# A change to a kernel

A Trainium2 kernel in raw Bass. Each change is traced through the code before it is run; then its result is given, and at the end why.

## The inputs

From the reference program:

~~~python
kernel_name = 'mk_adj_preln_d2_adj_r2_2d1a14'
~~~

The reference program's inputs, by name, type and shape:

~~~text
x: float32 [2048, 512]
adj: float32 [2048, 2048]
L0_gnn_W_seq: float32 [512, 512]
L0_gnn_a1: float32 [32]
L0_gnn_a2: float32 [32]
L0_gnn_W_out: float32 [512, 512]
L0_gnn_b_out: float32 [512]
L1_gnn_W: float32 [8, 512, 64]
L1_gnn_a1: float32 [8, 64]
L1_gnn_a2: float32 [8, 64]
L1_gnn_W1: float32 [256, 512]
L1_gnn_b1: float32 [256]
L1_gnn_W2: float32 [128, 256]
L1_gnn_b2: float32 [128]
L1_gnn_W3: float32 [256, 128]
L1_gnn_b3: float32 [256]
L1_gnn_W4: float32 [512, 256]
L1_gnn_b4: float32 [512]
~~~

## The kernel

This version passes the check below. Parts that the changes do not touch are left out, as marked.

~~~python
import concourse.bass as bass
from concourse import mybir
from contextlib import ExitStack
fp32 = mybir.dt.float32
fp32r = mybir.dt.float32r
bf16 = mybir.dt.bfloat16
fp8 = mybir.dt.float8e4
u8 = mybir.dt.uint8
i8 = mybir.dt.int8
u16 = mybir.dt.uint16
ALU = mybir.AluOpType
ACT = mybir.ActivationFunctionType
AX = mybir.AxisListType
RMAX = bass.bass_isa.ReduceOp.max
P = 128
N = 2048
F = 512
NT = N // P
KT = F // P
HALF = N // 2
CH = 4
NC = NT // CH
ONE8 = 56
S2 = 16
SC = 32
# ... lines 26 to 28 left out
def rows(it, n=P):
    return slice(it * n, (it + 1) * n) if isinstance(it, int) else bass.ds(it * n, n)
# ... lines 31 to 45 left out
def split_matmul(nc, out, left, right):
    n = len(left)
    for k in range(n):
# ... lines 49 to 51 left out
        last = nc.tensor.matmul(out, ll, rh, start=False, stop=(k == n - 1))
    return last
def score_matmul(nc, out, left, wa_parts):
    n = len(left)
    for k in range(n):
        high = (out[:, 0:2 * SC], left[k][0], wa_parts[:, k, :, :].rearrange("p a c -> p (a c)"))
        low = (out[:, 0:SC], left[k][1], wa_parts[:, k, 0, :])
        for at, stationary, moving in ((high, low) if k < n - 1 else (low, high)):
            last = nc.tensor.matmul(at, stationary, moving, start=(k == 0 and at is high[0]),
                                    stop=(k == n - 1 and at is high[0]))
# ... lines 62 to 68 stand in the diff
    PAIRS = H // 2
# ... lines 70 to 81 stand in the diff
    waits_over = sem(tag + "_waits_over")
    act_compared = sem(tag + "_act_compared")
    dve_compared = sem(tag + "_dve_compared")
    first_compared = sem(tag + "_first_compared")
    extra_compared = sem(tag + "_extra_compared")
    t_ready = sem(tag + "_t_ready")
    u_ready = sem(tag + "_u_ready")
    weighted = sem(tag + "_weighted")
    parts_ready = sem(tag + "_parts_ready")
    chunk_done = sem(tag + "_chunk_done")
    group_done = sem(tag + "_group_done")
    group_free = sem(tag + "_group_free")
# ... lines 94 to 102 left out
    s1_begun = sem(tag + "_s1_begun")
    if mean is not None:
        z_ready = sem(tag + "_z_ready")
        exp_ready = sem(tag + "_exp_ready")
        elu_ready = sem(tag + "_elu_ready")
        mean_summed = sem(tag + "_mean_summed")
        mean_ready = sem(tag + "_mean_ready")
# ... lines 110 to 120 stand in the diff
            def load(h, b):
                sp.dma_start(s1[:, b, :], s1_rows[h:h + 1, :].rearrange("a n -> (a n)").partition_broadcast(P)
                             if isinstance(h, int) else
                             s1_rows[bass.ds(h, 1), :].rearrange("a n -> (a n)").partition_broadcast(P)
                             ).then_inc(s1_loaded[b], 16)
            per = P // SC
            view = s1_rows.rearrange("c (g l p) -> l c g p", l=per, p=P)
            sp.wait_ge(s_rows_ready, 1)
            for t in range(per):
# ... lines 130 to 144 stand in the diff
        @block.gpsimd
        def _(pool):
            nc.gpsimd.memset(gm[:, H:H + 1], LIFT).then_inc(lifted, 1)
            if mean is not None:
                nc.gpsimd.memset(mean_w, 1.0 / N).then_inc(lifted, 1)
            pool.wait_ge(neg_ready, 1)
            nc.gpsimd.partition_all_reduce(g[:, :], gm[:, 0:H], P, RMAX).then_inc(max_ready, 1)
        @block.scalar
        def _(act):
# ... lines 154 to 160 stand in the diff
            act.activation(bd[:, 0, :, :], sh[:, :, :], ACT.Exp, bias=lift).then_inc(exps, 1)
            act.activation(bd[:, 1, :, :], sh[:, :, :], ACT.Exp, scale=SLOPE).then_inc(exps, 1)
            act.wait_ge(shifted, 3)
            act.activation(ratio[:, :, :], zr[:, :, :], ACT.Exp, scale=SLOPE - 1.0, bias=lift).then_inc(exps, 1)
            act.wait_ge(neg_ready, 2)
            def exp_output(h, part=None):
# ... lines 167 to 204 stand in the diff
        @block.vector
        def _(dve):
            def split_values(m, b, steps):
                h = 2 * m + b
                w = parts[:, b, 0:2 * NT, :, :]
                for c in steps:
                    if c == 0:
                        src = v[:, :, h * D1:(h + 1) * D1] if isinstance(h, int) else v[:, :, bass.ds(h * D1, D1)]
                        f = bd[:, :, :, h:h + 1] if isinstance(h, int) else bd[:, :, :, bass.ds(h, 1)]
                        nc.vector.tensor_tensor(w[:, :, :, 0].rearrange("p (x t) d -> p x t d", x=2),
                                                src.unsqueeze(1).to_broadcast([P, 2, NT, D1]),
                                                f.to_broadcast([P, 2, NT, D1]), ALU.mult).then_inc(weighted, 1)
                    elif c < 3:
                        dve.wait_ge(weighted, WEIGHT_STEPS * h + c)
                        nc.vector.tensor_tensor(w[:, :, :, c], w[:, :, :, c - 1], w.bitcast(bf16)[:, :, :, 2 * c - 1],
                                                ALU.subtract).then_inc(weighted, 1)
# ... lines 221 to 252 stand in the diff
                    dve.wait_ge(first_compared, na)
                    ne = sum(jt < (c + 1) * CH for jt in first_dve_tiles)
# ... lines 255 to 279 stand in the diff
                hs = slice(h, h + 1) if isinstance(h, int) else bass.ds(h, 1)
                vs = slice(h * D, h * D + D) if isinstance(h, int) else bass.ds(h * D, D)
                its = part_tiles(part)
# ... lines 283 to 289 stand in the diff
                    dve.wait_ge(post, STEPS * turn + 1)
                    nc.vector.tensor_tensor(sums[:, its, 0:D1], sums[:, its, 0:D1], sums[:, its, D1:2 * D1],
                                            ALU.add).then_inc(post, 1)
                if 2 in steps:
                    dve.wait_ge(post, STEPS * turn + 2)
                    nc.vector.reciprocal(sums[:, its, D1:D1 + 1], sums[:, its, D:D1]).then_inc(post, 1)
                    if mean is not None:
                        nc.vector.tensor_tensor(sums[:, its, D1 + 1:2 * D1],
                                                mean[:, vs].unsqueeze(1).to_broadcast([P, nt, D]),
                                                e_col[:, its].unsqueeze(2).to_broadcast([P, nt, D]),
                                                ALU.mult).then_inc(z_ready, 1)
                        dve.wait_ge(post, STEPS * turn + 3)
                        nc.vector.tensor_tensor(sums[:, its, D1:D1 + 1], sums[:, its, D1:D1 + 1],
                                                one_minus_e[:, its].unsqueeze(2), ALU.mult).then_inc(z_ready, 1)
                if 3 in steps:
                    by = sums[:, its, D1:D1 + 1].to_broadcast([P, nt, D])
                    if mean is None:
                        dve.wait_ge(post, STEPS * turn + 3)
                        nc.vector.tensor_tensor(v[:, its, vs], sums[:, its, 0:D], by, ALU.mult).then_inc(post, 1)
                        return
                    dve.wait_ge(z_ready, 4 * turn + 2)
                    nc.vector.tensor_tensor(sums[:, its, 0:D], sums[:, its, 0:D], by, ALU.mult).then_inc(z_ready, 1)
                    dve.wait_ge(z_ready, 4 * turn + 3)
                    nc.vector.tensor_tensor(sums[:, its, 0:D], sums[:, its, 0:D], sums[:, its, D1 + 1:2 * D1],
                                            ALU.add).then_inc(z_ready, 1)
            def elu(m, b, part=None):
# ... lines 316 to 318 left out
                turn = h + 1 if part == 1 else h
                dve.wait_ge(exp_ready, turn + 1)
                nc.vector.tensor_scalar(sums[:, its, D1 + 1:2 * D1], sums[:, its, D1 + 1:2 * D1], 1.0, -1.0, ALU.min,
                                        ALU.add).then_inc(elu_ready, 1)
                dve.wait_ge(elu_ready, 2 * turn + 1)
# ... lines 324 to 377 stand in the diff
            if e_col is not None:
                nc.vector.tensor_scalar(one_minus_e[:, :], e_col[:, :], -1.0, 1.0, ALU.mult,
                                        ALU.add).then_inc(neg_ready, 1)
# ... lines 381 to 387 stand in the diff
            nc.vector.tensor_tensor(zr[:, :, :], sc[:, :, 0:H], gb, ALU.add).then_inc(shifted, 1)
            dve.wait_ge(shifted, 2)
# ... lines 390 to 413 stand in the diff
                                           sc[:, per * gq:per * gq + per, :].rearrange("p t c -> p (t c)"),
                                           ident[:, :])
# ... lines 416 to 423 stand in the diff
                pe.wait_ge(lifted, 2)
                pe.wait_ge(s_rows_ready, 1)
                for jt in range(NT):
                    last = nc.tensor.matmul(ps[:, 0, :], mean_w,
                                            v[:, jt, :].rearrange("p (h d) -> p h d", d=D1)[:, :, 0:D],
                                            start=(jt == 0), stop=(jt == NT - 1))
# ... lines 430 to 472 stand in the diff
    dve.wait_ge(stats_ready, t + 1)
    dve.sem_inc(stats_seen, 1)
    nc.vector.bn_aggr(mv[:, b, :], stats[:, b, :]).then_inc(mean_ready, 1)
    dve.wait_ge(mean_ready, t + 1)
    nc.vector.tensor_scalar(var_eps[:, b, :], mv[:, b, 1:2], EPS, None, ALU.add).then_inc(var_ready, 1)
def attention_vectors(nc, tag, H, D, HA, w, w_parts, a_bc, prod, wa, wa_parts, sem, loads):
# ... lines 479 to 485 left out
    def load(eng, w_dram, a_dram):
        for kt in range(KT):
            eng.dma_start(w[:, kt, :].rearrange("p (h d) -> p h d", d=D), w_dram[kt]).then_inc(loaded, 16)
        for a, src in enumerate(a_dram):
            eng.dma_start(a_bc[:, a, :], src.partition_broadcast(P)).then_inc(loaded, 16)
    def product(eng, a, k0, k1):
        vec = a_bc[:, a, :].rearrange("p (h d) -> p h d", d=D)
        n = k1 - k0
        if n == 1:
            vec = vec.to_broadcast([P, H, D]) if HA == 1 else vec
            at, by = prod[:, KT * a + k0, :], w[:, k0, :]
            at, by = (ap.rearrange("p (h d) -> p h d", d=D) for ap in (at, by))
        else:
            vec = vec.unsqueeze(1).to_broadcast([P, n, H, D])
            at, by = prod[:, KT * a + k0:KT * a + k1, :], w[:, k0:k1, :]
            at, by = (ap.rearrange("p k (h d) -> p k h d", d=D) for ap in (at, by))
# ... lines 502 to 508 left out
    def act_part(act):
        if loads:
            act.wait_ge(loaded, 16 * PARTS)
        act.activation(w_parts[0][:, :, :], w[:, :, :], ACT.Copy).then_inc(high, 1)
# ... lines 513 to 536 left out
def first_transform(nc, tag, x_dram, adj_dram, w_dram, a_dram, v, mask, e_col, w, w_parts, a_bc, prod, wa, wa_parts,
                    xs, adj, adj_b, ident_b, deg, xn, h_parts, stats, mv, var_eps, half, rstd, sc, ident, ps, sem):
    H, D = 16, 32
    D1 = D + 1
    load_w, pool_w, act_w, dve_w, dve_wa2, dve_wa1, w_split = attention_vectors(
        nc, tag, H, D, 1, w, w_parts, a_bc, prod, wa, wa_parts, sem, loads=True)
# ... lines 543 to 564 left out
    with nc.Block() as block:
        @block.sync
        def _(sp):
            def step(s, k):
                if has_tile(s):
                    wait_from(sp, xn_ready, s - 3)
                    sp.dma_start(xs[:, k % 4, :], x_dram[rows(s), :]).then_inc(x_loaded[k % 4], 16)
                    wait_from(sp, deg_ready, s - 3)
                    sp.dma_start(adj[:, k % 4, :], adj_dram[rows(s), :]).then_inc(adj_loaded[k % 4], 16)
# ... lines 574 to 577 left out
        def _(pool):
            nc.gpsimd.memset(half[:, 0:1], -0.5).then_inc(const, 1)
            nc.gpsimd.memset(ident[:, :], 0.0).then_inc(const, 1)
# ... lines 581 to 584 left out
            nc.gpsimd.tensor_copy(ident_b[:, :], ident[:, :]).then_inc(const, 1)
            nc.gpsimd.memset(vh[:, :, :, D:D1], 1.0).then_inc(const, 1)
# ... lines 587 to 596 left out
        def _(act):
            def copy_mask(t, q):
                act.wait_ge(adj_turned, 2 * t + q + 1)
                act.activation(mask[:, 8 * q:8 * q + 8, rows(t)],
                               ps[:, 7, :].bitcast(bf16).rearrange("p (j i) -> p j i", i=P),
                               ACT.Copy, scale=float(ONE8)).then_inc(mask_act, 1)
            def step(s, k):
# ... lines 604 to 619 left out
                if has_tile(s - 2):
# ... lines 621 to 624 left out
                    act.activation(dst, ps[:, 2 + k % 2, :].rearrange("p (h d) -> p h d", d=D),
                                   ACT.Copy).then_inc(v_out, 1)
# ... lines 627 to 668 left out
        def _(pe):
            pe.wait_ge(const, 5)
            def turn_adj(t, k, q):
# ... lines 672 to 674 left out
                for j in range(8):
                    last = nc.tensor.transpose(ps[:, 6 + q, :].bitcast(bf16)[:, rows(j)],
                                               adj_b[:, k % 2, rows(8 * q + j)], ident_b[:, :])
                last.then_inc(adj_turned, 1)
            def step(s, k):
                if has_tile(s - 1):
# ... lines 681 to 683 left out
                    for kt in range(KT):
                        last = nc.tensor.transpose(ps[:, b, rows(kt)], xn[:, b, rows(kt)], ident[:, :])
# ... lines 686 to 702 left out
def middle(nc, tag, x_dram, x2_dram, v, out_w, out_parts, out_b, w, w_parts, a_bc, prod, wa, wa_parts, vt, a_parts,
           z, e, xs, xn, h_parts, stats, mv, var_eps, half, rstd, sc, v2, ident, ps, sem):
    H, D = 8, 64
    D1 = D + 1
    _, pool_w, act_w, dve_w, dve_wa2, dve_wa1, w_split = attention_vectors(
        nc, tag, H, D, H, w, w_parts, a_bc, prod, wa, wa_parts, sem, loads=False)
# ... lines 709 to 736 left out
    with nc.Block() as block:
# ... lines 738 to 855 left out
        def _(pe):
            def step(s, k):
                if has_tile(s):
                    pe.wait_ge(staged, s + 1)
                    wait_from(pe, a_low, s)
                    for kt in range(KT):
                        last = nc.tensor.transpose(ps[:, 0, rows(kt)], vt[:, k % 2, rows(kt)], ident[:, :])
# ... lines 863 to 873 left out
                if has_tile(s - 3):
# ... lines 875 to 877 left out
                    for kt in range(KT):
                        last = nc.tensor.transpose(ps[:, 1, rows(kt)], xn[:, b, rows(kt)], ident[:, :])
# ... lines 880 to 893 left out
def mlp(nc, tag, x, x2_dram, out, raw, wT, b_rows, b_col, b4, v, enc_parts, o, o_parts, ident,
        ps, sem):
    CT = 4
# ... lines 897 to 911 left out
    W1, W2, W3, W4 = 0, 1024, 1280, 1536
# ... lines 913 to 931 left out
    with nc.Block() as block:
        @block.sync
        def _(sp):
# ... lines 935 to 938 left out
            for c in range(4):
                sp.wait_ge(y_ready, CT * (c + 1))
                sp.dma_start(out[c * 512:(c + 1) * 512, :].rearrange("(t p) f -> p t f", p=P),
                             x[:, 4 * c:4 * c + 4, :]).then_inc(stored, 16)
            sp.wait_ge(stored, 64)
        @block.gpsimd
        def _(pool):
            for c in range(4):
                pool.wait_ge(x_loaded[c], 16)
                nc.gpsimd.tensor_tensor(x[:, CT * c:CT * c + CT, :], x[:, CT * c:CT * c + CT, :],
                                        b4[:, :].unsqueeze(1).to_broadcast([P, CT, F]), ALU.add).then_inc(xb_ready, 1)
        @block.scalar
        def _(act):
            def enc(it):
# ... lines 953 to 955 left out
                act.activation(enc_parts[0][:, it // CT % 2, :, rows(it % CT)],
                               ps[:, it % 2, :].rearrange("p (k i) -> p k i", i=P), ACT.Copy).then_inc(enc_high, 1)
# ... lines 958 to 969 left out
            for k in range(5):
                act.wait_ge(w_turned, k + 2)
                act.activation(wH[:, rows(k, F)], ps[:, 2 + k, :], ACT.Copy).then_inc(w_high, 1)
# ... lines 973 to 977 left out
        def _(dve):
            def enc(it):
                dve.wait_ge(enc_high, it + 1)
                at = (slice(None), it // CT % 2, slice(None), rows(it % CT))
                nc.vector.tensor_tensor(enc_parts[1][at], ps[:, it % 2, :].rearrange("p (k i) -> p k i", i=P),
                                        enc_parts[0][at].bitcast(fp32), ALU.subtract).then_inc(enc_low, 1)
# ... lines 984 to 1004 left out
        def _(pe):
            def enc(it):
                if it >= 2:
                    pe.wait_ge(enc_low, it - 1)
                for k in range(KT):
                    last = nc.tensor.transpose(ps[:, it % 2, rows(k)], v[:, it, rows(k)], ident[:, :])
                last.then_inc(turned, 1)
# ... lines 1012 to 1029 left out
            def fourth(it):
# ... lines 1031 to 1036 left out
                split_matmul(nc, ps[:, BANK4[it % 2], :],
                             [(o_parts[2][0][:, k, rows(it % CT)], o_parts[2][1][:, k, rows(it % CT)])
                              for k in range(2)],
                             [w_at(W4 + 512 * k, F) for k in range(2)]).then_inc(l4, 1)
            for it in (0, 1):
                enc(it)
            nc.tensor.transpose(ps[:, 7, 0:5], b_rows[:, :], ident[0:5, 0:5]).then_inc(w_turned, 1)
# ... lines 1044 to 1047 left out
            for n, (to, at) in enumerate(blocks):
                last = nc.tensor.transpose(ps[:, 2 + to // F, to % F:to % F + P], raw[:, at:at + P], ident[:, :])
                if n % 4 == 3:
                    last.then_inc(w_turned, 1)
# ... lines 1052 to 1054 left out
def build(nc, x, adj, w_seq, a1_0, a2_0, w_out, b_out, w_1, a1_1, a2_1, w1, b1, w2, b2, w3, b3, w4, b4, out):
    with ExitStack() as ctx:
# ... lines 1057 to 1061 left out
        s1_rows = [nc.dram_tensor(f"s1_rows{n}", [h, N], fp32, kind="Internal").ap() for n, h in enumerate((16, 8))]
        x2_dram = nc.dram_tensor("x2", [N, F], fp32, kind="Internal").ap()
        ps = ctx.enter_context(nc.psum_tensor("ps", [P, 8, F], fp32))
        mask = keep("mask", [P, NT, N], u8)
        v = keep("v", [P, NT, 16 * 33])
        ident = keep("ident", [P, P])
        e_col = keep("e_col", [P, NT])
        half = keep("half", [P, 2])
        v0, v1 = v[:, :, 0:16 * 33], v[:, :, 0:8 * 65]
        sc = keep("sc", [P, NT, SC])
        mean = sc[:, :, :].rearrange("p t c -> p (t c)")
        s1 = keep("s1", [P, 2, N])
        raw = s1[:, :, :].rearrange("p b n -> p (b n)")
        raw, b_rows, b4_all = raw[:, 0:2560], raw[0:5, 2560:2560 + P], raw[:, 3072:3072 + F]
        late = [(raw[:, 0:1024].rearrange("p (o k) -> p o k", k=512), w1.rearrange("(o p) k -> p o k", p=P)),
# ... lines 1077 to 1081 left out
        def transform_parts(own):
            return dict(
                w_parts=[own(f"w{n}", [P, KT, F], fp32r) for n in range(2)],
                prod=own("prod", [P, 2 * KT, F]), wa=own("wa", [P, KT, SC]),
                wa_parts=own("wa_parts", [P, KT, 2, SC], fp32r),
                xs=own("xs", [P, 4, F]), xn=own("xn", [P, 2, F]),
# ... lines 1088 to 1096 stand in the diff
                cut = lambda at: flat[:, at:at + NT * H].rearrange("p (t h) -> p t h", h=H)
                small += [cut(0), cut(NT * H), own("gm", [P, H + 1]), own("g", [P, H]),
                          own("shift", [P, 2, 2, NT]), own("one_minus_e", [P, NT])]
# ... lines 1100 to 1107 stand in the diff
            first_transform(nc, "t", x, adj, [w_seq[rows(kt), :].rearrange("p (h d) -> p h d", d=32) for kt in range(KT)],
                            (a1_0, a2_0), v0, mask, e_col, w=own("w", [P, KT, F]), a_bc=own("a_bc", [P, 2, 32]),
                            adj=own("adj", [P, 4, N]), adj_b=own("adj_b", [P, 2, N], bf16),
                            ident_b=own("ident_b", [P, P], bf16), deg=own("deg", [P, 2, 1]),
                            half=half[:, 0:1], sc=sc, ident=ident, ps=ps, sem=sem, **transform_parts(own))
        with ExitStack() as part:
            own = allocator(part, "n_")
            out_w, out_b, w = own("out_w", [P, KT, F]), own("out_b", [P, F]), own("w", [P, KT, F])
            a_bc = own("a_bc", [P, 2, F])
            prefetch = [(out_w[:, :, :], w_out.rearrange("(k p) n -> p k n", p=P)),
                        (out_b[:, :], b_out.partition_broadcast(P)),
                        (a_bc[:, 0, :], a1_1.rearrange("h d -> (h d)").partition_broadcast(P)),
# ... lines 1120 to 1132 stand in the diff
                own("b_col", [P, 5]), b4_all, v1, [own(f"enc{n}", [P, 2, KT, F], fp32r) for n in range(2)],
                [own(f"o{n}", [P, (2, 1, 2)[n], F]) for n in range(3)],
                [[own(f"o{n}{m}", [P, (2, 1, 2)[n], F], fp32r) for m in range(2)] for n in range(3)], ident, ps, sem)
NAMES = ["x", "adj", "L0_gnn_W_seq", "L0_gnn_a1", "L0_gnn_a2", "L0_gnn_W_out", "L0_gnn_b_out", "L1_gnn_W",
# ... lines 1137 to 1152 left out
~~~

## The check

Each version is built for the chip and then run in the instruction-level simulator with its race detector on. The run must end, and the outputs must be finite and agree with the reference within bounds. A version can fail by a data race, a semaphore race, a deadlock, NaN or inf, wrong values, a read of memory that it has not written, or a refusal by the build. The simulator fills memory that was never written with NaN and refuses most reads of bytes that still belong to an earlier tile.

## Change 1, to the kernel above

~~~diff
--- before.py
+++ after.py
@@ -62,7 +62,7 @@
     return last
 def take_scores(nc, to, sums):
     return nc.vector.tensor_reduce(to, sums[:, 0:2 * SC].rearrange("p (a c) -> p c a", a=2), AX.X, ALU.add)
-def attention(nc, tag, H, D, dve_tiles, first_dve_tiles, MT, drain_at, mask, v, sc, small, s_rows, s1_rows, t_buf, u_buf, s1,
+def attention(nc, tag, H, D, UNITS, m_chunks, dve_tiles, first_dve_tiles, mask, v, sc, small, s_rows, s1_rows, t_buf, u_buf, s1,
               parts, sums, ident, ps, sem, e_col=None, mean=None, mean_w=None, prefetch=(), prefetch_late=()):
     D1 = D + 1
     W3 = 3 * D1
@@ -70,12 +70,22 @@
     bd, ratio, neg_s2, sh, zr, gm, g, shift, one_minus_e = small
     act_tiles = [jt for jt in range(NT) if jt not in dve_tiles]
     NA, ND = len(act_tiles), len(dve_tiles)
-    NU = NC - MT // CH
+    QN, QT = N // UNITS, NT // UNITS
+    NG = QT // 4
+    TW = 8 * F // QT
+    CH = 2 * UNITS
+    NC = NT // CH
+    CHUNKS = 8
+    NU = NC - len(m_chunks)
+    MT = CH * len(m_chunks)
     EXTRA = len(first_dve_tiles)
     WEIGHT_STEPS = 4 if MT else 3
-    SPLIT_AT = (((), (), (), (0,)), ((), (1,), (2,), (3,))) if mean is None else (
-        ((), (), (), ()), ((), (0,), (1,), (2, 3)))
+    SPLIT_AT = ((), (), (), (0,), (), (1,), (2,), (3,)) if mean is None else ((), (), (), (), (), (0,), (1,), (2, 3))
     STEPS = 4 if mean is None else 3
+    psum = ps[:, :, :].rearrange("p b c -> p (b c)")
+    def own_rank(jt, chunks):
+        return CH * chunks.index(jt // CH) + jt % CH
+    u_chunks = [c for c in range(NC) if c not in m_chunks]
     s1_loaded = [sem(f"{tag}_s1_loaded{b}") for b in range(2)]
     act_shift = sem(tag + "_act_shift")
     dve_shift = sem(tag + "_dve_shift")
@@ -110,11 +120,14 @@
     prefetched = sem(tag + "_prefetched")
     def part_tiles(part):
         return slice(0, NT) if part is None else slice(NT // 2 * part, NT // 2 * (part + 1))
-    def half_row(n):
-        tiles = s1[:, 0, 0:HALF].rearrange("p (g l q) -> p l g q", l=P // SC, q=P)
+    GQ = QT // (P // SC)
+    def first_row(n):
+        tiles = s1[:, 0, 0:QN].rearrange("p (g l q) -> p l g q", l=P // SC, q=P)
         return tiles[:, 2 * n:2 * n + 2, :, :]
-    def half_sums(n):
-        return ps[:, 1 + n, :].rearrange("p (l g q) -> p l g q", l=2, q=P)
+    def first_sums(n):
+        return psum[:, F + n * QN // 2:F + (n + 1) * QN // 2].rearrange("p (l g q) -> p l g q", l=2, q=P)
+    def loaded_count(m, b):
+        return 16 * m if b == 0 and QN == N else 16 * m + 16
     with nc.Block() as block:
         @block.sync
         def _(sp):
@@ -130,15 +143,16 @@
                 sp.dma_start(view[t], s_rows[SC * t:SC * t + H, :].rearrange("c (g p) -> c g p", p=P)
                              ).then_inc(rows_stored, 16)
             sp.wait_ge(rows_stored, 16 * per)
-            sp.dma_start(s1[:, 0, HALF:N], s1_rows[0, HALF:N].partition_broadcast(P)).then_inc(s1_loaded[0], 16)
+            if QN < N:
+                sp.dma_start(s1[:, 0, QN:N], s1_rows[0, QN:N].partition_broadcast(P)).then_inc(s1_loaded[0], 16)
             load(1, 1)
             for dst, src in prefetch:
                 sp.dma_start(dst, src).then_inc(prefetched, 16)
             with sp.Fori(0, PAIRS - 1) as m:
                 for b in range(2):
-                    sp.wait_ge(t_ready, 4 * NC * m + 2 * NC * (b + 1))
+                    sp.wait_ge(t_ready, 2 * CHUNKS * m + CHUNKS * (b + 1))
                     load(2 * m + 2 + b, b)
-            sp.wait_ge(t_ready, 2 * NC * H)
+            sp.wait_ge(t_ready, CHUNKS * H)
             for dst, src in prefetch_late:
                 sp.dma_start(dst, src).then_inc(prefetched, 16)
             sp.wait_ge(prefetched, 16 * (len(prefetch) + len(prefetch_late)))
@@ -154,7 +168,7 @@
             act.wait_ge(sc_turned, 1)
             act.activation(s_rows[:, :], ps[:, 0, :], ACT.Copy).then_inc(s_rows_ready, 1)
             act.wait_ge(sc_turned, 2)
-            act.activation(half_row(0), half_sums(0), ACT.Copy).then_inc(s1_begun, 1)
+            act.activation(first_row(0), first_sums(0), ACT.Copy).then_inc(s1_begun, 1)
             act.wait_ge(shifted, 1)
             act.wait_ge(lifted, 1)
             lift = gm[:, H:H + 1]
@@ -167,38 +181,40 @@
                 its = part_tiles(part)
                 act.wait_ge(z_ready, 4 * (h + 1 if part == 1 else h) + 4)
                 act.activation(sums[:, its, D1 + 1:2 * D1], sums[:, its, 0:D], ACT.Exp).then_inc(exp_ready, 1)
-            def unit(m, k, first=False):
-                b, half = k // 2, k % 2
+            def unit(m, b, half, first=False):
+                u = 2 * UNITS * m + UNITS * b + half
+                first_unit = first and b == 0 and half == 0
                 if half == 0:
                     h = 2 * m + b
                     hs = slice(h, h + 1) if isinstance(m, int) else bass.ds(h, 1)
                     act.activation(shift[:, 0, b, :].unsqueeze(2), neg_s2[:, :, hs], ACT.Copy).then_inc(act_shift, 1)
                     act.wait_ge(act_shift, 2 * m + b + 1)
-                if first and k == 0:
+                if first_unit:
                     act.wait_ge(s1_begun, 2)
-                elif half == 0 or (first and k == 1):
-                    act.wait_ge(s1_loaded[b], 16 * m + 16)
-                first_unit = first and k == 0
+                elif half == 0 or (first and b == 0):
+                    act.wait_ge(s1_loaded[b], loaded_count(m, b))
                 for c in range(NC):
                     if c < NC - 1:
-                        act.wait_ge(chunk_done, (NC - 1) * (4 * m + k) + c + 1)
+                        act.wait_ge(chunk_done, (NC - 1) * u + c + 1)
                     else:
-                        act.wait_ge(group_done, 8 * m + 2 * k + 2)
+                        act.wait_ge(group_done, NG * u + NG)
                     for jt in range(CH * c, CH * (c + 1)):
                         if jt not in act_tiles or (first_unit and jt in first_dve_tiles):
                             continue
-                        act.activation(t_buf[:, half, jt, :].bitcast(i8), s1[:, b, half * HALF:(half + 1) * HALF],
+                        act.activation(t_buf[:, half, jt, :].bitcast(i8), s1[:, b, half * QN:(half + 1) * QN],
                                        ACT.Sign, bias=shift[:, 0, b, jt:jt + 1], scale=-1.0
                                        ).then_inc(first_compared if first_unit else act_compared, 1)
                     if mean is not None and half == 1 and c == 0 and (b or not first):
                         exp_output(2 * m + b - 1)
                 if first_unit:
                     act.sem_inc(act_compared, NA)
-            for k in range(4):
-                unit(0, k, first=True)
+            for b in range(2):
+                for half in range(UNITS):
+                    unit(0, b, half, first=True)
             with act.Fori(0, PAIRS - 1) as m:
-                for k in range(4):
-                    unit(m + 1, k)
+                for b in range(2):
+                    for half in range(UNITS):
+                        unit(m + 1, b, half)
             if mean is not None:
                 exp_output(H - 1, part=0)
                 exp_output(H - 1, part=1)
@@ -221,32 +237,33 @@
                     else:
                         if MT:
                             dve.wait_ge(weighted, WEIGHT_STEPS * h + 3)
-                            nc.vector.tensor_scalar(parts[:, b, 2 * NT:2 * NT + MT, :, :],
-                                                    parts[:, b, NT:NT + MT, :, :], -1.0, None, ALU.mult
-                                                    ).then_inc(weighted, 1)
+                            every_other = lambda ap: ap.rearrange("p (n x c) d e -> p n x (c d e)", x=2, c=CH)[:, :, 0, :]
+                            nc.vector.tensor_scalar(
+                                parts[:, b, 2 * NT:2 * NT + MT, :, :].rearrange("p (n c) d e -> p n (c d e)", c=CH),
+                                every_other(parts[:, b, NT:2 * NT, :, :]), -1.0, None, ALU.mult).then_inc(weighted, 1)
                         dve.wait_ge(weighted, WEIGHT_STEPS * (h + 1))
                         dve.sem_inc(parts_ready, 1)
             def take_shift(m, b):
                 h = 2 * m + b
                 hs = slice(h, h + 1) if isinstance(h, int) else bass.ds(h, 1)
                 nc.vector.tensor_copy(shift[:, 1, b, :].unsqueeze(2), neg_s2[:, :, hs]).then_inc(dve_shift, 1)
-            def compare(m, k, c):
-                b, half = k // 2, k % 2
+            def compare(m, b, half, c):
+                first_unit = isinstance(m, int) and m == 0 and b == 0 and half == 0
                 for tiles, done in ((dve_tiles, dve_compared), (first_dve_tiles, extra_compared)):
-                    if tiles is first_dve_tiles and not (isinstance(m, int) and 4 * m + k == 0):
+                    if tiles is first_dve_tiles and not first_unit:
                         continue
                     for jt in tiles:
                         if CH * c <= jt < CH * (c + 1):
-                            nc.vector.tensor_scalar(t_buf[:, half, jt, :], s1[:, b, half * HALF:(half + 1) * HALF],
+                            nc.vector.tensor_scalar(t_buf[:, half, jt, :], s1[:, b, half * QN:(half + 1) * QN],
                                                     shift[:, 1, b, jt:jt + 1], float(ONE8), ALU.is_gt,
                                                     ALU.mult).then_inc(done, 1)
-            def masks(m, k, c):
-                half = k % 2
+            words = lambda ap: ap.bitcast(u16)
+            def masks(m, b, half, c):
+                u = 2 * UNITS * m + UNITS * b + half
                 jts = slice(c * CH, (c + 1) * CH)
-                words = lambda ap: ap.bitcast(u16)
                 t = words(t_buf[:, half, jts, :])
-                mk = words(mask[:, jts, half * HALF:(half + 1) * HALF])
-                first_unit = isinstance(m, int) and 4 * m + k == 0
+                mk = words(mask[:, jts, half * QN:(half + 1) * QN])
+                first_unit = isinstance(u, int) and u == 0
                 na = sum(jt < (c + 1) * CH and not (first_unit and jt in first_dve_tiles) for jt in act_tiles)
                 nd = sum(jt < (c + 1) * CH for jt in dve_tiles)
                 if first_unit:
@@ -255,25 +272,26 @@
                     if ne:
                         dve.wait_ge(extra_compared, ne)
                 else:
-                    dve.wait_ge(act_compared, (4 * m + k) * NA + na)
+                    dve.wait_ge(act_compared, NA * u + na)
                 if nd:
-                    dve.wait_ge(dve_compared, (4 * m + k) * ND + nd)
+                    dve.wait_ge(dve_compared, ND * u + nd)
                 nc.vector.tensor_tensor(t, t, mk, ALU.bitwise_and).then_inc(t_ready, 1)
-            def rest(m, k, c):
-                half = k % 2
+            def rest(m, b, half, c):
+                u = 2 * UNITS * m + UNITS * b + half
+                if c in m_chunks:
+                    return
                 jts = slice(c * CH, (c + 1) * CH)
-                words = lambda ap: ap.bitcast(u16)
-                if c < MT // CH:
-                    return
-                dve.wait_ge(t_ready, (4 * m + k) * NC + c + 1)
-                nc.vector.tensor_tensor(words(u_buf[:, half, c * CH - MT:(c + 1) * CH - MT, :]), words(t_buf[:, half, jts, :]),
-                                        words(mask[:, jts, half * HALF:(half + 1) * HALF]),
+                at = CH * u_chunks.index(c)
+                dve.wait_ge(t_ready, NC * u + c + 1)
+                nc.vector.tensor_tensor(words(u_buf[:, half, at:at + CH, :]), words(t_buf[:, half, jts, :]),
+                                        words(mask[:, jts, half * QN:(half + 1) * QN]),
                                         ALU.bitwise_xor).then_inc(u_ready, 1)
-            def drain(n, half, g):
-                dve.wait_ge(group_done, n + 5)
-                it = half * (NT // 2) + 4 * g
+            def drain(u, half, g):
+                dve.wait_ge(group_done, NG * u + g + 1 + NG * UNITS)
+                it = half * QT + 4 * g
                 nc.vector.tensor_reduce(sums[:, it:it + 4, :],
-                                        ps[:, 4 * g:4 * g + 4, 0:2 * W3].rearrange("p k (m c) -> p k m c", c=3),
+                                        psum[:, 4 * g * TW:4 * (g + 1) * TW].rearrange("p (k w) -> p k w", w=TW)
+                                        [:, :, 0:2 * W3].rearrange("p k (m c) -> p k m c", c=3),
                                         AX.X, ALU.add).then_inc(group_free, 1)
             def normalise(m, b, steps=range(4), part=None):
                 h = 2 * m + b
@@ -283,7 +301,7 @@
                 nt = its.stop - its.start
                 turn = h + 1 if part == 1 else h
                 if 0 in steps:
-                    dve.wait_ge(group_free, 4 * h + (4 if part == 0 else 6))
+                    dve.wait_ge(group_free, 4 * h + (2 if part == 0 else 4) + NG)
                     nc.vector.tensor_tensor(sums[:, its, D1:2 * D1], sums[:, its, D1:2 * D1],
                                             ratio[:, its, hs].to_broadcast([P, nt, D1]), ALU.mult).then_inc(post, 1)
                 if 1 in steps:
@@ -324,54 +342,52 @@
                 nc.vector.tensor_tensor(v[:, its, vs], sums[:, its, 0:D], sums[:, its, D1 + 1:2 * D1],
                                         ALU.max).then_inc(elu_ready, 1)
                 dve.wait_ge(elu_ready, 2 * turn + 2)
-            def unit(m, k, first=False, last=False):
-                b, half = k // 2, k % 2
-                before = not first or k > 0
-                n = 8 * m + 2 * k - 2
-                head_before = (m if b else m - 1, 1 - b)
-                head_after = (m + b, 1 - b)
-                if half == 0 and (ND or (first and k == 0)):
-                    dve.wait_ge(dve_shift, 2 * m + b + 1)
-                    if not (first and k == 0):
-                        dve.wait_ge(s1_loaded[b], 16 * m + 16)
-                if first and k == 0:
-                    dve.wait_ge(s1_begun, 2)
-                if first and k == 1 and ND:
-                    dve.wait_ge(s1_loaded[0], 16)
-                compare(m, k, 0)
-                for c in range(NC):
-                    masks(m, k, c)
+            def head(m, b, first=False, last=False):
+                before = b or not first
+                after = not (last and b)
+                head_before, head_after = (m if b else m - 1, 1 - b), (m + b, 1 - b)
+                for n in range(CHUNKS):
+                    half, c = n // NC, n % NC
+                    first_unit = not before and half == 0
+                    if c == 0 and (ND or first_unit):
+                        if half == 0:
+                            dve.wait_ge(dve_shift, 2 * m + b + 1)
+                        if first_unit:
+                            dve.wait_ge(s1_begun, 2)
+                        elif half == 0 or not before:
+                            dve.wait_ge(s1_loaded[b], loaded_count(m, b))
+                    if c == 0:
+                        compare(m, b, half, 0)
+                    masks(m, b, half, c)
                     if c < NC - 1:
-                        compare(m, k, c + 1)
-                    elif half == 1 and ND and not (last and b):
+                        compare(m, b, half, c + 1)
+                    elif half == UNITS - 1 and ND and after:
                         take_shift(*head_after)
-                    if half == 0 and (b or not first):
-                        if c == 2:
-                            normalise(*head_before, steps=(1,))
-                        elif c == 3 and mean is None:
-                            normalise(*head_before, steps=(3,))
-                    rest(m, k, c)
-                    if first and k == 0 and c == 0:
+                    if before and n == 2:
+                        normalise(*head_before, steps=(1,))
+                    elif before and n == 3 and mean is None:
+                        normalise(*head_before, steps=(3,))
+                    rest(m, b, half, c)
+                    if first_unit and c == 0:
                         if mean is not None:
                             dve.wait_ge(mean_summed, 1)
                             nc.vector.tensor_copy(mean[:, :], ps[:, 0, :]).then_inc(mean_ready, 1)
                             dve.wait_ge(neg_ready, 3)
                             dve.wait_ge(mean_ready, 1)
                         dve.wait_ge(s_rows_ready, 1)
-                        dve.sem_inc(group_free, 2)
-                    if mean is not None and half == 1 and c == 0 and (b or not first):
+                        dve.sem_inc(group_free, NG)
+                    if mean is not None and before and n == NC:
                         elu(*head_before)
-                    if before:
-                        for g in range(2):
-                            if drain_at[g] == c:
-                                drain(n + g, 1 - half, g)
-                    if half == 0 and (b or not first):
-                        if c == 1:
-                            normalise(*head_before, steps=(0,))
-                        elif c == 2:
-                            normalise(*head_before, steps=(2,) if mean is None else (2, 3))
-                    if not (last and b):
-                        split_values(*head_after, steps=SPLIT_AT[half][c])
+                    if c == 1 and not first_unit:
+                        u = 2 * UNITS * m + UNITS * b + half - 1
+                        for g in range(NG):
+                            drain(u, (half - 1) % UNITS, g)
+                    if before and n == 1:
+                        normalise(*head_before, steps=(0,))
+                    elif before and n == 2:
+                        normalise(*head_before, steps=(2,) if mean is None else (2, 3))
+                    if after:
+                        split_values(*head_after, steps=SPLIT_AT[n])
             nc.vector.tensor_reduce(gm[:, 0:H], sc[:, :, S2:S2 + H].rearrange("p t h -> p h t"), AX.X,
                                     ALU.max).then_inc(neg_ready, 1)
             nc.vector.tensor_scalar(neg_s2[:, :, :], sc[:, :, S2:S2 + H], -1.0, None, ALU.mult).then_inc(neg_ready, 1)
@@ -381,7 +397,7 @@
             dve.wait_ge(neg_ready, 2)
             take_shift(0, 0)
             dve.wait_ge(sc_turned, 2)
-            nc.vector.tensor_copy(half_row(1), half_sums(1)).then_inc(s1_begun, 1)
+            nc.vector.tensor_copy(first_row(1), first_sums(1)).then_inc(s1_begun, 1)
             dve.wait_ge(max_ready, 1)
             gb = g[:, :].unsqueeze(1).to_broadcast([P, NT, H])
             nc.vector.tensor_tensor(sh[:, :, :], sc[:, :, S2:S2 + H], gb, ALU.subtract).then_inc(shifted, 1)
@@ -390,24 +406,24 @@
             nc.vector.tensor_scalar(zr[:, :, :], zr[:, :, :], 0.0, None, ALU.max).then_inc(shifted, 1)
             dve.wait_ge(exps, 3)
             split_values(0, 0, range(4))
-            for k in range(4):
-                unit(0, k, first=True)
+            for b in range(2):
+                head(0, b, first=True)
             with dve.Fori(0, PAIRS - 2) as m:
-                for k in range(4):
-                    unit(m + 1, k)
-            for k in range(4):
-                unit(PAIRS - 1, k, last=True)
+                for b in range(2):
+                    head(m + 1, b)
+            for b in range(2):
+                head(PAIRS - 1, b, last=True)
             for part in range(2):
-                if part == 1:
-                    drain(4 * H - 2, 1, 0)
-                    drain(4 * H - 1, 1, 1)
+                if UNITS == 1 or part == 1:
+                    for group in range(2):
+                        drain(UNITS * H - 1, UNITS - 1, group + (2 * part if UNITS == 1 else 0))
                 normalise(PAIRS - 1, 1, part=part)
                 if mean is not None:
                     elu(PAIRS - 1, 1, part=part)
         @block.tensor
         def _(pe):
-            pe.sem_inc(group_done, 4)
-            pe.sem_inc(chunk_done, 2 * (NC - 1))
+            pe.sem_inc(group_done, NG * UNITS)
+            pe.sem_inc(chunk_done, UNITS * (NC - 1))
             per = P // SC
             for gq in range(NT // per):
                 last = nc.tensor.transpose(ps[:, 0, rows(gq)],
@@ -416,8 +432,8 @@
             last.then_inc(sc_turned, 1)
             pe.wait_ge(s_rows_ready, 1)
             for l in range(per):
-                last = nc.tensor.matmul(ps[:, 1 + l // 2, 2 * P * (l % 2):2 * P * (l % 2 + 1)],
-                                        ident[:, l * SC:l * SC + 1].to_broadcast([P, P]), s_rows[:, 0:2 * P],
+                last = nc.tensor.matmul(psum[:, F + GQ * P * l:F + GQ * P * (l + 1)],
+                                        ident[:, l * SC:l * SC + 1].to_broadcast([P, P]), s_rows[:, 0:GQ * P],
                                         start=True, stop=True)
             last.then_inc(sc_turned, 1)
             if mean is not None:
@@ -430,43 +446,47 @@
                 last.then_inc(mean_summed, 1)
             def moving(b, at):
                 return parts[:, b, at, :, :].rearrange("p x d c -> p x (d c)").bitcast(bf16)[:, :, 1::2]
-            def unit(m, k):
-                b, half = k // 2, k % 2
+            def unit(m, b, half):
+                u = 2 * UNITS * m + UNITS * b + half
                 if half == 0:
                     pe.wait_ge(parts_ready, 2 * m + b + 1)
                 for c in range(NC):
-                    if c < MT // CH:
-                        pe.wait_ge(t_ready, 4 * NC * m + NC * k + c + 1)
+                    if c in m_chunks:
+                        pe.wait_ge(t_ready, NC * u + c + 1)
                     else:
-                        pe.wait_ge(u_ready, 4 * NU * m + NU * k + c - MT // CH + 1)
-                    for g in range(2):
+                        pe.wait_ge(u_ready, NU * u + u_chunks.index(c) + 1)
+                    for g in range(NG):
                         if c == 0:
-                            pe.wait_ge(group_free, 8 * m + 2 * k + g + 1)
+                            pe.wait_ge(group_free, NG * u + g + 1)
                         if c == 0 or g == 0:
                             pe.sem_inc(waits_over, 1)
                         for it in range(4 * g, 4 * g + 4):
-                            query = slice(half * HALF + it * P, half * HALF + (it + 1) * P)
+                            query = slice(half * QN + it * P, half * QN + (it + 1) * P)
+                            first_in_bank = it * TW % F == 0
+                            last_in_bank = (it + 1) * TW % F == 0
                             for jt in range(CH * c, CH * (c + 1)):
                                 t_tile = t_buf[:, half, jt, rows(it)].bitcast(fp8)
-                                if jt < MT:
-                                    out_t = ps[:, it, 0:2 * W3]
-                                    t_values = moving(b, slice(jt, jt + 2 * NT + 1, 2 * NT))
+                                if c in m_chunks:
+                                    minus = 2 * NT + own_rank(jt, m_chunks)
+                                    out_t = psum[:, it * TW:it * TW + 2 * W3]
+                                    t_values = moving(b, slice(jt, minus + 1, minus - jt))
                                     others = mask[:, jt, query].bitcast(fp8)
                                 else:
-                                    out_t = ps[:, it, 0:W3]
+                                    out_t = psum[:, it * TW:it * TW + W3]
                                     t_values = moving(b, slice(jt, jt + 1))
-                                    others = u_buf[:, half, jt - MT, rows(it)].bitcast(fp8)
-                                nc.tensor.matmul(out_t, t_tile, t_values, start=(jt == 0), stop=False)
-                                last = nc.tensor.matmul(ps[:, it, W3:2 * W3], others,
+                                    others = u_buf[:, half, own_rank(jt, u_chunks), rows(it)].bitcast(fp8)
+                                nc.tensor.matmul(out_t, t_tile, t_values, start=(jt == 0 and first_in_bank), stop=False)
+                                last = nc.tensor.matmul(psum[:, it * TW + W3:it * TW + 2 * W3], others,
                                                         moving(b, slice(NT + jt, NT + jt + 1)),
-                                                        start=False, stop=(jt == NT - 1))
+                                                        start=False, stop=(jt == NT - 1 and last_in_bank))
                         if c == NC - 1:
                             last.then_inc(group_done, 1)
                     if c < NC - 1:
                         last.then_inc(chunk_done, 1)
             with pe.Fori(0, PAIRS) as m:
-                for k in range(4):
-                    unit(m, k)
+                for b in range(2):
+                    for half in range(UNITS):
+                        unit(m, b, half)
 def layer_norm_stats(nc, dve, x, b, stats, mv, var_eps, sems, t):
     stats_ready, stats_seen, mean_ready, var_ready = sems
     nc.vector.bn_stats(stats[:, b, :], x).then_inc(stats_ready, 1)
@@ -1088,9 +1108,10 @@
                 h_parts=[own(f"h{n}", [P, 2, KT, P], fp32r) for n in range(2)],
                 stats=own("stats", [P, 2, 6]), mv=own("mv", [P, 2, 2]), var_eps=own("var_eps", [P, 2, 1]),
                 rstd=own("rstd", [P, 2, 1]))
-        def attend(n, tag, H, D, dve_tiles, first_dve_tiles, MT, drain_at, vv, **more):
+        def attend(n, tag, H, D, UNITS, m_chunks, dve_tiles, first_dve_tiles, vv, **more):
             with ExitStack() as part:
                 own = allocator(part, tag)
+                MT = 2 * UNITS * len(m_chunks)
                 small = [own("bd", [P, 2, NT, H]), own("ratio", [P, NT, H]), own("neg_s2", [P, NT, H])]
                 sums = own("sums", [P, NT, 2 * (D + 1)])
                 flat = sums[:, :, :].rearrange("p t c -> p (t c)")
@@ -1100,8 +1121,9 @@
                 s_rows = flat[:, 512:1024]
                 if n:
                     more["mean_w"] = flat[:, 1024:1024 + P]
-                attention(nc, tag, H, D, dve_tiles, first_dve_tiles, MT, drain_at, mask, vv, sc, small, s_rows, s1_rows[n],
-                          own("t_buf", [P, 2, NT, HALF], u8), own("u_buf", [P, 2, NT - MT, HALF], u8),
+                attention(nc, tag, H, D, UNITS, m_chunks, dve_tiles, first_dve_tiles, mask, vv, sc, small, s_rows, s1_rows[n],
+                          own("t_buf", [P, UNITS, NT, N // UNITS], u8),
+                          own("u_buf", [P, UNITS, NT - MT, N // UNITS], u8),
                           s1, own("parts", [P, 2, 2 * NT + MT, D + 1, 3]), sums, ident, ps, sem, **more)
         with ExitStack() as part:
             own = allocator(part, "t_")
@@ -1120,13 +1142,13 @@
                         (a_bc[:, 1, :], a2_1.rearrange("h d -> (h d)").partition_broadcast(P))]
             prefetch += [(w[:, kt, :].rearrange("p (h d) -> p h d", d=64), w_1[:, rows(kt), :].rearrange("h p d -> p h d"))
                          for kt in range(KT)]
-            attend(0, "a0", 16, 32, (7, 11, 15), (2, 3, 6, 14), 8, (1, 1), v0, prefetch=prefetch)
+            attend(0, "a0", 16, 32, 1, (0, 2, 4, 6), (5, 9, 13), (1, 3), v0, prefetch=prefetch)
             own = allocator(part, "m_")
             middle(nc, "m", x, x2_dram, v0, out_w, [own(f"out{n}", [P, KT, F], fp32r) for n in range(2)], out_b, w=w,
                    a_bc=a_bc, vt=own("vt", [P, 2, F]), a_parts=[own(f"a{n}", [P, 2, KT, P], fp32r) for n in range(2)],
                    z=own("z", [P, 2, F]), e=own("e", [P, 2, F]), half=half, sc=sc, v2=v1, ident=ident, ps=ps, sem=sem,
                    **transform_parts(own))
-        attend(1, "a1", 8, 64, (), (2, 3, 6, 7, 10, 11, 14), 0, (1, 1), v1, e_col=e_col, mean=mean, prefetch_late=late)
+        attend(1, "a1", 8, 64, 2, (), (), (2, 3, 6, 7, 10, 11, 14), v1, e_col=e_col, mean=mean, prefetch_late=late)
         with ExitStack() as part:
             own = allocator(part, "p_")
             mlp(nc, "p", own("x", [P, NT, F]), x2_dram, out, raw, [own(f"wT{n}", [P, 2560], fp32r) for n in range(2)], b_rows,
~~~

### Trace

1. Hunks in order:
- `attention` takes `UNITS, m_chunks` and derives QN, QT, NG, TW, CH, NC, MT; PSUM is addressed flat through `psum`.
- `half_row`/`half_sums` become `first_row`/`first_sums`; `loaded_count` is new.
- Sync: the second-half load becomes conditional, and the `t_ready` counts use `CHUNKS`.
- ACT `unit`: unit number `u`, waits on `chunk_done` and `group_done`, `t_buf` slot `half`.
- DVE: the negated parts are gathered by `every_other`; `compare`, `masks`, `rest`, `drain` and the waits of `normalise` are renumbered; `unit` becomes `head`, and the tail changes.
- PE: initial increments, row broadcast, and the unit loop with `first_in_bank`.
- `attend`: `t_buf` is `[P, UNITS, NT, N // UNITS]`, and `u_buf` alike. The calls give (1, m (0,2,4,6), dve (5,9,13), first (1,3)) and (2, (), (), ...).

2. Derived constants. Call 0: QN=2048, QT=16, NG=4, TW=256, CH=2, NC=8, MT=8, NU=4, NA=13, ND=3, 2*W3=198. Call 1: QN=1024, QT=8, NG=2, TW=512, CH=4, NC=4, MT=0, 2*W3=390. Both widths fit TW. `t_buf` is 32768 bytes per partition either way and `u_buf` keeps its size, so space does not grow.

3. First row. In call 0, GQ=4: four matmuls of 512 columns at 512+512l fill banks 1 to 4, one bank each. ACT reads columns 512:1536 (banks 1, 2) and DVE 1536:2560 (banks 3, 4), each after `sc_turned` 2. The first unit waits `s1_begun` 2 on both engines. In call 1, GQ=2 gives 256 columns per matmul, as before. Closed.

4. Does sharing a bank between two query tiles break accumulation? With TW=256, it=0 and it=1 share bank 0. At jt=0, it=0 starts and clears the bits of the whole bank; it=1 then runs with start=False and finds clear bits, so it overwrites. The Trainium skill's PSUM page allows exactly this: the start flag only on the first matmul issued in that bank and quadrant, with disjoint columns. Columns 0:198 and 256:454 are disjoint. it=1's own start is never true, so nothing clears it=0. Closed.

5. Parts. `every_other` on tiles NT:2NT with n=4, x=2, c=2 and x=0 picks 0,1,4,5,8,9,12,13. `own_rank` for jt=5 is 2*1+1=3, and the fourth picked is 5. `slice(jt, minus+1, minus-jt)` yields jt and minus. Values agree.

6. Drain counts. `group_done` starts at NG*UNITS=4; `drain(u, half, g)` waits 4u+g+5, which is group g of unit u finished. `group_free` starts at 4; after head h it is 4h+8, and `normalise` step 0 waits 4h+4+4. Call 1: 2+4(h+1)=4h+6, and the wait is 4h+4+2. The tail with UNITS=1, part 0, drains groups 0 and 1 and waits 4h+6, which is 4+4h+2. PE's unit u waits 4u+g+1. All agree.

7. s1 loads. In call 0 `loaded_count(1, 0)`=16, met by the first load into buffer 0; m=0, b=0 uses `s1_begun`. Buffer 1: `load(1,1)` gives 16 and the wait is 16. Reload waits 16m+8(b+1) on `t_ready`, whose masks follow all compares of that head. Closed.

8. ACT's reuse of the now single `t_buf` slot. In unit 1, chunk c waits `chunk_done` 7+c+1; the start value is 7, so PE has finished chunk c of unit 0. The last chunk waits `group_done` 8. ACT is covered chunk by chunk.

9. DVE's reuse of the same slot. `compare` holds no wait; it writes `t_buf[:, half, jt, :]` for tiles 5, 9, 13, in chunks 2, 4, 6. Question: what orders unit 1's write of tile 5 after PE's read of tile 5 in unit 0? Order at n=1 in `head`: `masks(m, b, half, 1)`, then `compare(m, b, half, c + 1)` with chunk 2, then `rest`, and only then `if c == 1 and not first_unit:` the drains.
- `masks` for chunk 1 waits `act_compared` NA*u+na = 13+4, so ACT has finished tiles 0 to 3.
- ACT's tiles 2 and 3 waited `chunk_done` 7+2=9, so PE has finished chunks 0 and 1 of unit 0. Chunk 2 would need 10.

10. Other orderings that could reach DVE before that compare:
- `dve_shift` and `s1_loaded[1]` come from DVE itself and a DMA that waits on no PE count.
- `dve_compared` is DVE's own; chunk 1 has nd=0.
- The earlier drain concerns no unit before unit 0; in a middle unit u it covers u-2 only.
- The split steps of unit 0 wait on `weighted`, also DVE's own.
- `waits_over` is incremented by PE, and no printed line waits on it.
So nothing before the drain's `group_done` wait reflects PE's chunk 2 of unit u-1.

11. Follow it to the machine. PE in unit 0, chunk 2 (an m chunk) reads `t_buf[:, 0, 5, rows(it)]` as stationary for 16 query tiles across four groups, after `t_ready` 3. DVE in unit 1 may write all 2048 bytes of that row after `chunk_done` 9. Since UNITS=1, `half` is 0 in both, so the addresses are identical. The read and the write are unordered; in the previous code the slot alternated and the older unit had been drained. Separate engines need a semaphore between them.

12. Tiles 9 and 13: their compares run at n=3 and n=5, after the drains at n=1 waited for every group of unit u-1. Covered. `rest` chunk 1 overwrites `u_buf` tiles 0 and 1 after `masks(1)`, hence after `chunk_done` for chunk 1; later ones follow the drains. `parts` for the next head is written from n=3, also after them. Call 1 has no `dve_tiles`, so it avoids the hole.

13. Deadlock check: the drain in unit u needs PE's chunk 7 of u-1, fed by DVE work already issued; PE's unit u needs `group_free` from those drains. No cycle.

14. Weighing: the counts, PSUM sharing and space hold. The one open edge is tile 5 of call 0, present from unit 1 onward, between DVE's compare and PE's stationary read. A happens-before detector should report it, well before values could be compared. The forecast is a data race.

Verdict before the run: it fails with a data race (chance of passing: 8 in 100).

### Result

The version failed with a data race.

~~~text
RaceCondition: Single-core race (core 0)
WRITE(a0t_buf) without proper synchronization with prior op READ(a0t_buf) which is PE instruction #779, but this WRITE is only synchronized with PE instructions through #776.
Prior Instruction I-2074 :  PE Matmult out=[dt.float32@ps_set:[[4096, 128], [1, 198]]] in=[dt.bfloat16@a0parts_set+991:[[15840, 128], [5940, 2], [2, 99]], dt.float8e4@a0t_buf_set+10240:[[32768, 128], [1, 128]]] start_tensor_calc=False stop_tensor_calc=False tile_size=(128, 128) tile_position=(0, 0) 
Current Instruction I-1384 : DVE TensorScalarPtr out=[dt.uint8@a0t_buf_set+10240:[[32768, 128], [1, 2048]]] in=[dt.float32@s1_set+2048:[[4096, 128], [1, 2048]], dt.float32@a0shift_set+53:[[64, 128], [1, 1]], 56] op0=AluOpType.is_gt reverse0=False op1=AluOpType.mult reverse1=False apply_transpose=False is_tensor_scalar_addr=False is_scalar_tensor_tensor=False is_tensor_tensor_scan=False negate_second_output=False  update:S[a0_dve_compared]++1
~~~

## Why change 1 failed

Another version passed the same check. Against the failing version:

~~~diff
--- before.py
+++ after.py
@@ -249,6 +249,8 @@
                 nc.vector.tensor_copy(shift[:, 1, b, :].unsqueeze(2), neg_s2[:, :, hs]).then_inc(dve_shift, 1)
             def compare(m, b, half, c):
                 first_unit = isinstance(m, int) and m == 0 and b == 0 and half == 0
+                if UNITS == 1 and c < NC - 1 and any(jt // CH == c for jt in dve_tiles):
+                    dve.wait_ge(chunk_done, (NC - 1) * (2 * m + b) + c + 1)
                 for tiles, done in ((dve_tiles, dve_compared), (first_dve_tiles, extra_compared)):
                     if tiles is first_dve_tiles and not first_unit:
                         continue
~~~

In call 0 `UNITS` is 1, so `t_buf` is allocated as `[P, UNITS, NT, N // UNITS]` with one slot. Consecutive heads therefore use the same rows. The message names tile 5: `a0t_buf_set+10240` is 5*2048. The write takes `shift` element 53 = 32+16+5, so b=1. The read takes `parts` element 991 = 5*198+1, so b=0.

In `head`, after `masks` of chunk 1, `compare(m, b, half, c + 1)` writes tile 5. `compare` holds no wait. In unit 1, `masks` of chunk 1 waited `act_compared` 13+4. Through ACT that proves only `chunk_done` 7+2=9, that is, chunks 0 and 1 of unit 0. PE reads tile 5 in chunk 2, which `chunk_done` 10 would mark. The drains, which would cover it, come later under `if c == 1`.

Before the change `t_buf` had two slots alternating by `half`, and the drain in the unit between covered the older reads.

The repair's `dve.wait_ge(chunk_done, (NC - 1) * (2 * m + b) + c + 1)` asks for 10 here and cures the fault. Deciding rule, from the code and the message: the last reader of a tile in the slot, when it is another engine, must be awaited before that tile's rewrite. The Trainium skill calls unsynchronised access by independent engines a real hazard, so on a chip PE could read the next head's comparisons in tile 5 (not run).

The trace in hindsight. The forecast was right. Steps 9 to 11 decided it: the path from PE through ACT to DVE stops at `chunk_done` 9, and tile 5 needs 10, the value the repair waits for in unit 1. Recounted and agreeing: 7+c+1 in step 8, 13+4 in step 9, 4u+g+5 in step 6. Step 10's remark on `waits_over` rests on printed lines only, since some lines are left out. Step 12 holds tiles 9 and 13 to be covered by the drains at n=1; the message names only tile 5 and the repair also waits for them, so no run separates that point. The passing version keeps the PSUM sharing of step 4, the counts of step 6 and the waits of step 13, adding only the one on `chunk_done`, and it passed, which settles those doubts for the simulator.

To carry over. When a change removes alternate slots from a buffer, check for each writing engine that a wait that covers the last reader of that very tile, directly or through another engine, stands before the write; a drain that comes only after the write does not cover it.
